# A change to a kernel

A Trainium2 kernel in raw Bass. Each change is traced through the code before it is run; then its result is given, and at the end why.

## The inputs

From the reference program:

~~~python
kernel_name = 'mk_gnn_resnorm_d1_gnn_r32_d9e19a'
~~~

The reference program's inputs, by name, type and shape:

~~~text
x: float32 [3125, 128]
src: int32 [50000]
dst: int32 [50000]
L0_gnn_q1_w: float32 [128, 256]
L0_gnn_q1_b: float32 [256]
L0_gnn_k1_w: float32 [128, 256]
L0_gnn_k1_b: float32 [256]
L0_gnn_v1_w: float32 [128, 256]
L0_gnn_v1_b: float32 [256]
L0_gnn_s1_w: float32 [128, 128]
L0_gnn_s1_b: float32 [128]
L0_gnn_q2_w: float32 [128, 256]
L0_gnn_q2_b: float32 [256]
L0_gnn_k2_w: float32 [128, 256]
L0_gnn_k2_b: float32 [256]
L0_gnn_v2_w: float32 [128, 256]
L0_gnn_v2_b: float32 [256]
L0_gnn_s2_w: float32 [128, 128]
L0_gnn_s2_b: float32 [128]
L0_gnn_lin1_w: float32 [128, 128]
L0_gnn_lin1_b: float32 [128]
L0_gnn_lin2_w: float32 [128, 128]
L0_gnn_lin2_b: float32 [128]
~~~

## The kernel

This version passes the check below. Parts that the changes do not touch are left out, as marked.

~~~python
import concourse.bass as bass
import numpy as np
from concourse import mybir
from concourse.alu_op_type import AluOpType as ALU
from contextlib import ExitStack
P = 128
NODES, EDGES, F, HEADS = 3125, 50000, 128, 2
CHUNKS = -(-EDGES // P)
BINS = -(-NODES // P)
SLOTS = BINS * P
PAD_NODE = SLOTS - 1
FULL = EDGES // P
TAIL = EDGES - FULL * P
CT = -(-CHUNKS // P)
SIZES = (26, 36, 44) + 4 * (48,) + (44, 40, 34)
STARTS = tuple(int(n) for n in np.cumsum((0,) + SIZES))
NBLK, BLK, STEPS = len(SIZES), max(SIZES), STARTS[-1]
RING = 98
# ... lines 19 to 24 left out
TAIL_SLOTS = 24
NB = 3
G = 4
BR = G * HEADS + 2
# ... lines 29 to 45 stand in the diff
BLOCK_OF = tuple(j for j in range(NBLK) for _ in range(SIZES[j]))
assert CHUNKS + BINS - 1 <= STEPS and STEPS % BC == 0 and STEPS % RB == 0
SPAN = BINS - 1
assert RING > SPAN + max(SIZES) + S_SLOTS + 1 and CHUNKS < 4 * RING
assert LATE_ROWS + 2 * (ROW_SETS - 1) < LATE_DST and LATE_MASKS + T_AHEAD + 2 <= MASK_TILE
assert LATE_MASKS + 2 + BINS <= SIZES[0] + S_SLOTS
def group(g):
    k = min(G, BINS - g * G)
    return g * G, k, k * P
def program(nc, A, out):
    f32, i32, bf16 = mybir.dt.float32, mybir.dt.int32, mybir.dt.bfloat16
    ACT = mybir.ActivationFunctionType
    AX = mybir.AxisListType.X
    x_d, src_d, dst_d = A["x"], A["src"], A["dst"]
# ... lines 60 to 62 left out
    with ctx:
        def sb(name, shape, dt=f32):
            return ctx.enter_context(nc.sbuf_tensor(name, shape, dt))
# ... lines 66 to 72 left out
        def lender(whole):
            used = [0]
            def lend(shape, dt=f32):
                n = int(np.prod(shape))
                w = n // 2 if dt == bf16 else n
                v = whole[:, used[0]:used[0] + w]
                used[0] += w
                v = v if dt == f32 else v.bitcast(dt)
                if len(shape) == 2:
                    v = v.rearrange("p (a b) -> p a b", a=shape[0])
                if len(shape) == 3:
                    v = v.rearrange("p (a b c) -> p a b c", a=shape[0], b=shape[1])
                return v
            return lend
        tmp = lender(acc[:, :, :].rearrange("p t c -> p (t c)"))
        src_i = tmp([CT, P], i32)
        dst_i = tmp([CT, P], i32)
        src_f = tmp([CT, P])
        dst_f = tmp([CT, P])
        before = tmp([CT, STEPS])
        sel = tmp([CT, STEPS])
        step_f = tmp([STEPS])
        step128 = tmp([STEPS])
        ends = sb("ends", [P, CT, ENDS])
        table_f = table[:, :, :, :].rearrange("p t a c -> p t (a c)").bitcast(f32)
        tmp = lender(table_f[:, 0:MASK_TILE, :].rearrange("p t c -> p (t c)"))
        wq = tmp([2, HEADS * F])
# ... lines 100 to 107 stand in the diff
        dl_rb = tmp([NBLK, P], bf16)[0:BLK]
        same = tmp([NBLK, P], bf16)[0:BLK]
        firsts = tmp([STEPS])[0:2]
        lasts = tmp([STEPS])[0:2]
        single = tmp([STEPS])[0:2]
        joined = tmp([STEPS])[0:2]
        bias_rows = tmp([G * F])[0:BP + BR]
        bias_top = tmp([G * F], bf16)[0:BP + BR]
        tmp = lender(table_f[:, 0:MASK_TILE, :].rearrange("p t c -> p (t c)"))
        skip = tmp([BINS, F])
        tmp = lender(table_f[:, MASK_TILE:BINS, :].rearrange("p t c -> p (t c)"))
        h_out = [tmp([G, F]) for _ in range(2)]
        tmp = lender(gathered[:, :, :].rearrange("p s c -> p (s c)"))
        u_n = [tmp([G * HEADS, F]) for _ in range(2)]
        uT = [tmp([HEADS, G * P]) for _ in range(2)]
        den = tmp([NGR, G * HEADS])
        rden = tmp([NGR, G * HEADS])
        stats = tmp([BINS, 6])
        mv = tmp([BINS, 2])
        vare = tmp([BINS])
# ... lines 128 to 136 stand in the diff
        keyprev = sb("keyprev", [P, CT])
        part128 = sb("part128", [P, 1])
        src_e = sb("src_e", [P, CT * P], i32)
        ring_f = sb("ring_f", [P, 3, CT])
        ndl_e = sb("ndl_e", [P, STEPS])
        bin_i = sb("bin_i", [1, STEPS], i32)
        tile_i = sb("tile_i", [1, STEPS, 2], i32)
        slot_i = sb("slot_i", [1, STEPS], i32)
        link = sb("link", [2, STEPS + 1])
# ... lines 146 to 148 left out
        seg_f = sb("seg_f", [BLK, NBLK, P], bf16)
        seg_b = sb("seg_b", [BLK, NBLK, P], bf16)
# ... lines 151 to 154 left out
        ones = sb("ones", [2, P])
        zeros = sb("zeros", [P, CW])
        col_f = sb("col_f", [P, P])
        col_b = sb("col_b", [P, P], bf16)
        ncol_b = sb("ncol_b", [P, P], bf16)
        part_f = sb("part_f", [P, 1])
        wv = sb("wv", [P, 2, HEADS * F])
        wskip = sb("wskip", [P, 2, F])
        bq = sb("bq", [P, 2, HEADS])
        bk = sb("bk", [P, 2, HEADS])
        bias_b = sb("bias_b", [BK, 2, G * F], bf16)
        has = sb("has", [P, 2, 3, BP])
        ratio = sb("ratio", [BK, 2, P], bf16)
        qk = sb("qk", [P, 2, CW])
        bias3 = sb("bias3", [65, 2, CW], bf16)
# ... lines 170 to 181 left out
        run_b = sb("run_b", [2, BLK + 1])
# ... lines 183 to 194 left out
        ps = ctx.enter_context(nc.psum_tensor("ps", [P, 8, 512], f32))
        bank_t = [ps[:, i, :] for i in (0, 1, 2)]
        bank_u = [ps[:, i, :] for i in (3, 4, 5)]
        bank_s, bank_r = ps[:, 6, :], ps[:, 7, :]
        bank_x = [ps[:, 0, :], ps[:, 1, :]]
        bank_h1 = ps[:, 2, :]
# ... lines 201 to 209 stand in the diff
        skip_mm skip_read
        t_mm part1 left_ready part2 part3 var_ready std_ready shift_ready y_ready y_out""".split()
        S = {n: sem(n) for n in SEMS}
        got = [sem(f"got{k}") for k in range(GQ)]
        h_saved = [sem(f"h_saved{k}") for k in range(2)]
        rows_out = [sem(f"rows_out{k}") for k in range(ROW_SETS)]
        dl_in = [sem(f"dl_in{k}") for k in range(2)]
# ... lines 217 to 225 stand in the diff
        def chain(eng, s, base=0):
            n = [0]
            def link_(ins):
# ... lines 229 to 278 left out
        def _(sp):
            three = (CT - 1) * P
            for d, t, s, pads in ((src_d, src_i, S["src_in"], S["src_pad"]), (dst_d, dst_i, S["edges_in"], S["pads_set"])):
                sp.dma_start(t[:, 0:CT - 1, :],
                             d[0:three * P].rearrange("(t p e) -> p t e", p=P, e=P)).then_inc(s, 16)
                sp.wait_ge(pads, 1)
                sp.dma_start(t[0:FULL - three, CT - 1, :],
# ... lines 286 to 303 stand in the diff
                    sp.dma_start(dl_d[STARTS[j]:STARTS[j + 1], :], dl_rb[0:SIZES[j], j, :]).then_inc(rows_out[w], 16)
            store_rows(0)
            sp.wait_ge(rows_out[0], 16 * G)
            for n in range(2):
                spread_rows(sp, n)
            for l in range(2):
                for c in range(CHUNKS):
                    n = l * CHUNKS + c
# ... lines 312 to 314 left out
                    sp.wait_ge(got[n % GQ], 16 * (n // GQ + 1))
                    sp.sem_inc(landed[l], 1)
                if l == 0:
                    for g in range(NGR):
                        t0, k, _ = group(g)
                        sp.wait_ge(S["rows_read"], g + 1)
                        sp.dma_start(h_d.rearrange("(t p) f -> p t f", p=P)[:, t0:t0 + k, :],
                                     h_out[g % 2][:, 0:k, :]).then_inc(h_saved[g % 2], 16)
            for g in range(NGR):
                t0, k, _ = group(g)
                sp.wait_ge(S["y_ready"], g + 1)
# ... lines 326 to 328 left out
                else:
                    assert k == 1
                    sp.dma_start(out[t0 * P:NODES, :], x_rows[0:NODES - t0 * P, t0, :]).then_inc(S["y_out"], 16)
            sp.wait_ge(S["y_out"], 16 * NGR)
        @block.gpsimd
        def _(pool):
            def iota(t, step, n, base_step):
                return nc.gpsimd.iota(t, [[step, n]], base=0, channel_multiplier=base_step,
                                      allow_small_or_imprecise_dtypes=True)
            nc.gpsimd.memset(src_i[:, CT - 1, :], 0).then_inc(S["src_pad"], 1)
# ... lines 339 to 346 stand in the diff
            nc.gpsimd.memset(zeros[:, :], 0.0)
            iota(chunk_f[:, :], P, CT, 1)
            iota(chunk128[:, :], P * P, CT, P)
            iota(step_f, 1, STEPS, 0)
            iota(step128, P, STEPS, 0)
            iota(part128[:, :], 0, 1, P).then_inc(S["consts_set"], 1)
            nc.gpsimd.memset(gathered[:, :, F:C1], 1.0).then_inc(S["ones_set"], 1)
            for l, rows in enumerate((x_d, h_d)):
                if l == 1:
                    for k in range(2):
                        pool.wait_ge(h_saved[k], 16 * len(range(k, NGR, 2)))
                    nc.gpsimd.memset(gathered[:, :, F:C1], 1.0).then_inc(S["ones_set"], 1)
                for c in range(CHUNKS):
                    n = l * CHUNKS + c
                    if l == 0 and c in (0, P):
                        pool.wait_ge(S["prep_copied" if c else "src_e_ready"], 1)
                    if c >= RING:
                        pool.wait_ge(S["u_ready"], l * STEPS + c - RING + SPAN + 1)
                    if n >= GQ:
                        pool.wait_ge(got[n % GQ], 16 * (n // GQ))
                    nc.gpsimd.indirect_dma_start(
                        out=gathered[:, c % RING, 0:F], out_offset=None, in_=rows[:, :],
                        in_offset=bass.IndirectOffsetOnAxis(ap=src_e[:, c:c + 1], axis=0),
# ... lines 370 to 407 stand in the diff
                nc.scalar.copy(xT[:, t0 * P:t0 * P + w], bank_x[g % 2][:, 0:w]).then_inc(S["xT_ready"], 1)
            def split(l, k):
                n = l * BINS + k
                if k < BINS:
                    if l == 0 and k == MASK_TILE:
                        act.wait_ge(S["masks_ready"], 1)
                        for w in range(ROW_SETS):
                            act.wait_ge(rows_out[w], 16 * len(range(G * w, min(G * (w + 1), NBLK))))
# ... lines 416 to 421 stand in the diff
                    act.wait_ge(S["left_ready"], n)
                    nc.scalar.copy(table[:, k - 1, 1, :], left[:, (n - 1) % 2, :]).then_inc(S["part2"], 1)
            def scan(l, j, piece):
                s, r = l * NBLK + j, SIZES[j]
                if piece == 0:
                    act.wait_ge(S["row_tp"], s + 1)
                    nc.scalar.copy(a_row[0:r, :, :].rearrange("p h e -> p (h e)"),
# ... lines 429 to 433 left out
                if piece == 8:
                    act.wait_ge(S["off_tp"], s + 1)
                    nc.scalar.copy(below[:, j % 2, :, 0:r], bank_s[:, 256:256 + 2 * r].rearrange("p (h e) -> p h e", h=HEADS)
                                   ).then_inc(S["below_ready"], 1)
# ... lines 438 to 443 stand in the diff
                    last = nc.scalar.copy(bias_b[BP * part:BP * part + BR, l, :], bias_rows[BP * l:BP * l + BR, :])
                if part < 2:
                    last = nc.scalar.copy(bias_top, bias_rows)
                last.then_inc(S["bias_top_ready"], 1)
            def spread_ahead(l, a):
                n = l * per_layer + a // BC + 2
                if n < 2 * per_layer:
                    act.wait_ge(S["hot_t_ready"], n - 1)
                    if l == 0 and n < per_layer:
                        w = BLOCK_OF[(n + 1) * BC - 1] // G
                        if w != BLOCK_OF[n * BC - 1] // G:
                            act.wait_ge(rows_out[w], 16 * len(range(G * w, min(G * (w + 1), NBLK))))
                    spread_rows(act, n)
            def far_apart(l, c):
                if l * STEPS + c >= UN:
                    act.wait_ge(S["whot_ready"], l * STEPS + c - UN + 1)
                nc.scalar.activation(apart[:, c % UN, :], col_b[:, :], ACT.Square,
                                     bias=ndl_e[:, c:c + 1]).then_inc(S["apart_act"], 1)
            def weigh(l, c):
                n, j = l * STEPS + c, BLOCK_OF[c]
                if c == STARTS[j]:
                    act.wait_ge(S["below_ready"], l * NBLK + j + 1)
                if by_dve[c]:
                    act.wait_ge(S["apart_dve"], made(l, c, True))
                else:
                    act.wait_ge(S["apart_act"], made(l, c, False))
                if n >= UN:
                    act.wait_ge(S["u_ready"], n - UN + 1)
                for h in range(HEADS):
                    o = c - STARTS[j]
                    last = nc.scalar.activation(whot[:, c % UN, h, :], apart[:, c % UN, :], ACT.Exp, scale=FAR,
                                                bias=below[:, j % 2, h, o:o + 1])
                last.then_inc(S["whot_ready"], 1)
            for l in range(2):
                for k in range(T_AHEAD + 1):
                    split(l, k)
                for t, (a, s, cs) in enumerate(slots()):
# ... lines 481 to 491 left out
                    if k is not None and 0 <= k < BINS:
                        if l == 0 and k == 0:
                            act.wait_ge(S["masks_ready"], 1)
                        nc.scalar.copy(acc[:, k, :], zeros[:, :]).then_inc(S["acc_clear"], 1)
# ... lines 496 to 502 left out
                for g in range(NGR + 3):
                    if g < NGR:
# ... lines 505 to 510 left out
                        nc.scalar.copy(uT[g % 2][:, 0, 0:w], bank_x[g % 2][:, 0:w]).then_inc(S["uT0_ready"], 1)
                        if l == 1:
                            nc.scalar.copy(uT[g % 2][:, 1, 0:w], bank_h1[:, 0:w]).then_inc(S["uT1_ready"], 1)
                    if l == 0 and 2 <= g < NGR + 2:
# ... lines 515 to 517 left out
                        nc.scalar.copy(xT[:, t0 * P:t0 * P + w], bank_b[:, 0:w]).then_inc(S["hT_ready"], 1)
# ... lines 519 to 522 left out
                    if l == 1 and g >= 3:
                        t0, k, _ = group(g - 3)
                        act.wait_ge(S["shift_ready"], g - 2)
                        for t in range(t0, t0 + k):
                            last = nc.scalar.activation(x_rows[:, t, :], x_rows[:, t, :], ACT.Identity,
                                                        scale=rstd[:, t:t + 1], bias=shift[:, t:t + 1])
                        last.then_inc(S["y_ready"], 1)
        @block.tensor
        def _(pe):
            PE = mybir.EngineType.PE
            pe.wait_ge(S["ident_ready"], 1)
# ... lines 534 to 558 stand in the diff
                    pe.wait_ge(S["xT_ready"], g - 1)
                for t in range(k):
# ... lines 561 to 570 stand in the diff
                    pe.wait_ge(S["weights_tp_copied"], m - 1)
# ... lines 572 to 595 stand in the diff
                    pe.wait_ge(S["prep_copied"], PREP)
                    nc.tensor.matmul(bank_r[:, 0:STEPS], ones[0:1, :], firsts[0:1], start=True, stop=True
                                     ).then_inc(S["first_mm"], 1)
            def make_t(l, k):
                n = l * BINS + k
                if l == 0 and k == 0:
                    pe.wait_ge(S["qk_ready"], 4)
                    pe.wait_ge(S["bias_ready"], 1)
# ... lines 604 to 609 stand in the diff
                    pe.wait_ge(S["left_ready"], n - NB + 1)
                nc.tensor.matmul(bank_u[n % NB][:, 0:CW], xT[:, k * P:(k + 1) * P], qk[:, l, :], start=True, stop=False)
                nc.tensor.matmul(bank_u[n % NB][:, 0:CW], ones_b[:, :], bias3[:, l, :],
                                 start=False, stop=True).then_inc(S["t_mm"], 1)
# ... lines 614 to 619 stand in the diff
                    last = nc.tensor.matmul(bank_x[g % 2][:, t * P:(t + 1) * P], xT[:, (t0 + t) * P:(t0 + t + 1) * P],
                                            wskip[:, l, :], start=True, stop=True)
                last.then_inc(S["skip_mm"], 1)
            def step_t(l, t, b, count):
                n = l * STEPS + t
                if t % BC == 0:
                    pe.wait_ge(S["hot_t_ready"], n // BC + 1)
                if n >= NB:
                    pe.wait_ge(S["alpha_ready"], n - NB + 1)
# ... lines 629 to 633 left out
                last.then_inc(S["t_ready"], 1)
            def step_u(l, c, slot):
# ... lines 636 to 638 left out
                pe.wait_ge(S["whot_ready"], n + 1)
# ... lines 640 to 644 left out
            def scan(l, j, piece):
                s, r = l * NBLK + j, SIZES[j]
                if piece == 0:
                    pe.wait_ge(S["alpha_ready"], l * STEPS + STARTS[j + 1])
# ... lines 649 to 673 left out
            for l in range(2):
# ... lines 675 to 677 left out
                for t, (a, s, cs) in enumerate(slots()):
                    if l == 0:
                        late_prepare(a)
                    if a is not None:
                        if a + T_AHEAD + 2 < BINS:
# ... lines 683 to 688 stand in the diff
                            if k % RB == RB - LOAD_AHEAD and k + LOAD_AHEAD < STEPS:
                                b_next = tiles_of(PE, k + LOAD_AHEAD)
                            if k < BINS:
                                pe.wait_ge(S["part3"], l * BINS + k + 1)
# ... lines 693 to 749 left out
        def _(dve):
            DVE = mybir.EngineType.DVE
            V = nc.vector
# ... lines 753 to 758 stand in the diff
            dve.wait_ge(S["src_tp"], 1)
            V.tensor_copy(src_e[:, 0:P], bank_t[0][:, 0:P]).then_inc(S["src_e_ready"], 1)
            def copied(r, ins):
                ins.then_inc(S["prep_copied"], 1)
# ... lines 763 to 839 stand in the diff
                    dve.wait_ge(S["part1"], n + 1)
                    if n >= 2:
                        dve.wait_ge(S["part3"], n - 1)
                    V.tensor_tensor(left[:, n % 2, :], bank_u[n % NB][:, 0:CW], table[:, k, 0, :],
                                    ALU.subtract).then_inc(S["left_ready"], 1)
                if k >= 1:
                    dve.wait_ge(S["part2"], n)
                    V.tensor_tensor(table[:, k - 1, 2, :], left[:, (n - 1) % 2, :], table[:, k - 1, 1, :],
                                    ALU.subtract).then_inc(S["part3"], 1)
            def penalty(o, i):
                return V.tensor_scalar(o, i, 1.0, BIG, ALU.subtract, ALU.mult)
            def masks():
# ... lines 852 to 864 left out
                step(penalty(carry_b[:, :], rev(joined)))
            def first_hots():
                dve.wait_ge(S["first_mm"], 1)
                for j in range(NBLK):
                    last = V.tensor_scalar(first_hot[:, j:j + 1], bank_r[:, STARTS[j]:STARTS[j] + 1], part_f[:, 0:1], None,
# ... lines 870 to 875 stand in the diff
                for part in range(2):
                    if a == LATE_BIAS[part] + 1:
                        dve.wait_ge(S["bias_top_ready"], part + 1)
# ... lines 879 to 885 stand in the diff
                    masks()
                if a == LATE_MASKS + 1:
                    first_hots()
            def one_hot_t(q):
                dve.wait_ge(dl_in[q % 2], 16 * (q // 2 + 1))
                V.tensor_scalar(hot_t[:, q % 2, :, :].rearrange("p k e -> p (k e)"), dl_bc[:, q % 2, :],
                                part_f[:, 0:1], None, ALU.is_equal).then_inc(S["hot_t_ready"], 1)
            def step_alpha(l, t, slot):
                n, j = l * STEPS + t, BLOCK_OF[t]
                if n >= 2:
                    dve.wait_ge(S["alpha_ready"], n - 1)
                dve.wait_ge(S["t_ready"], n + 1)
# ... lines 898 to 902 left out
                last.then_inc(S["alpha_ready"], 1)
            def far_apart(l, c):
                n = l * STEPS + c
                if n >= UN:
                    dve.wait_ge(S["whot_ready"], n - UN + 1)
                V.tensor_scalar(apart[:, c % UN, :], ncol_b[:, :], ndl_e[:, c:c + 1], None,
                                ALU.not_equal).then_inc(S["apart_dve"], 1)
            def read_skip(l, g):
# ... lines 911 to 915 left out
                else:
                    rows = x_rows[:, t0:t0 + k, :]
                    V.tensor_tensor(rows, rows, product, ALU.add).then_inc(S["skip_read"], 1)
            def step_add(l, c, b):
# ... lines 920 to 924 left out
                V.tensor_tensor(bin_acc, bank_u[n % NB][:, 0:CW], bin_acc, ALU.add).then_inc(S["u_added"], 1)
            def scan(l, j, piece):
                s = l * NBLK + j
                ln = chain(dve, S["scan_step"], s * SCAN_LINKS + {1: 0, 3: 1, 5: 4, 6: 6, 7: 7}.get(piece, 0))
                p0, r = STARTS[j], SIZES[j]
# ... lines 930 to 936 left out
                if piece == 3:
# ... lines 938 to 944 left out
                    V.tensor_tensor(link_m[:, 1, 0:r], run_b[:, BLK - r + 1:BLK + 1], linkneg[:, p0 + 1:p0 + r + 1],
                                    ALU.add).then_inc(S["link_m_ready"], 1)
                    ln(V.scalar_tensor_tensor(out=drop[:, 0:1], in0=run_b[:, BLK - r:BLK - r + 1], scalar=run_f[:, 0:1],
                                              in1=run_f[:, 0:1], op0=ALU.max, op1=ALU.subtract))
                    V.tensor_tensor(drop[:, 1:2], drop[:, 0:1], link[:, p0:p0 + 1], ALU.mult).then_inc(S["drop_ready"], 1)
                    ln(V.tensor_copy(run_f[:, 0:1], run_f[:, r:r + 1]))
                if piece == 5:
# ... lines 952 to 954 left out
                    V.tensor_scalar(shrink_d[:, :], ident[0:2, 0:2], shrink[:, 0:1], None,
                                    ALU.mult).then_inc(S["shrink_d_ready"], 1)
# ... lines 957 to 967 left out
                if piece == 7:
                    dve.wait_ge(S["factor_mm"], s + 1)
                    ln(V.tensor_scalar(shrink_1[:, :], bank_r[:, 300:302], 1.0, None, ALU.subtract))
                    V.tensor_scalar(factor[:, :], shrink_1[:, :], first_hot[:, j:j + 1], 1.0,
                                    ALU.mult, ALU.add).then_inc(S["scan_step"], 1)
            def rescale(l, j, b):
                s = l * NBLK + j
                dve.wait_ge(S["scan_step"], (s + 1) * SCAN_LINKS)
                if s > 0:
                    dve.wait_ge(S["u_added"], l * STEPS + STARTS[j])
# ... lines 978 to 983 left out
            for l in range(2):
# ... lines 985 to 991 left out
                for t, (a, s, cs) in enumerate(slots()):
# ... lines 993 to 1008 left out
                    for c in cs:
                        if c == 0:
                            dve.wait_ge(S["acc_clear"], (l + 1) * BINS)
# ... lines 1012 to 1029 left out
                def normalise(g):
# ... lines 1031 to 1042 left out
                    V.tensor_tensor(u_n[g % 2][:, 0:2 * k, :], sums[:, :, 0:F],
                                    r.rearrange("p (t o) -> p t o", o=1).to_broadcast([P, 2 * k, F]),
                                    ALU.mult).then_inc(S["un_ready"], 1)
                normalise(0)
                for g in range(NGR + 3):
# ... lines 1048 to 1055 left out
                    if 2 <= g < NGR + 2:
# ... lines 1057 to 1059 left out
                        if l == 0:
# ... lines 1061 to 1063 left out
                            V.tensor_tensor(h_out[q % 2][:, 0:k, :], skip[:, t0:t0 + k, :],
                                            bank_p[q % 2][:, 0:w].rearrange("p (t f) -> p t f", t=k),
                                            ALU.add).then_inc(S["rows_read"], 1)
                        else:
                            rows = x_rows[:, t0:t0 + k, :]
                            V.tensor_tensor(rows, rows, bank_p[q % 2][:, 0:w].rearrange("p (t f) -> p t f", t=k),
                                            ALU.add).then_inc(S["rows_read"], 1)
# ... lines 1071 to 1077 left out
                            V.tensor_scalar(vare[:, t0:t0 + k], mv[:, t0:t0 + k, 1], EPS_LN, None,
                                            ALU.add).then_inc(S["var_ready"], 1)
# ... lines 1080 to 1103 left out
~~~

## The check

Each version is built for the chip and then run in the instruction-level simulator with its race detector on. The run must end, and the outputs must be finite and agree with the reference within bounds. A version can fail by a data race, a semaphore race, a deadlock, NaN or inf, wrong values, a read of memory that it has not written, or a refusal by the build. The simulator fills memory that was never written with NaN and refuses most reads of bytes that still belong to an earlier tile.

## Change 1, to the kernel above

~~~diff
--- before.py
+++ after.py
@@ -29,17 +29,21 @@
 BP = 32
 BK = 2 * BP + BR
 ENDS = 97
-MASK_TILE = 12
+LATE_TILE, MASK_TILE = 10, 12
 PE_AHEAD = 1
 SKIP_SLOT, SKIP_EVERY = 5, 3
 T_AHEAD = 2
-LATE_ROWS, LATE_DST, LATE_MASKS = 1, 6, 7
+LATE_ENDS, LATE_ROWS, LATE_DST, LATE_MASKS = 1, 1, 6, 7
+LATE_BIAS_2, LATE_SKIP = 3, 5
 LATE_BIAS = (2, 4, 6)
 EARLY_CHUNKS = 8
 NGR = -(-BINS // G)
 C1 = F + 1
 CW = HEADS * C1
 ROW_SETS = -(-NBLK // G)
+BANDS = tuple((P * t, min(P * t + P + BINS, STEPS)) for t in range(CT))
+CUTS = sorted({n for band in BANDS for n in band})
+REGIONS = tuple((a, b, tuple(t for t, (lo, hi) in enumerate(BANDS) if lo <= a and b <= hi)) for a, b in zip(CUTS, CUTS[1:]))
 BIG = 1e30
 EPS_LN = 1e-5
 FAR = -1e4
@@ -100,8 +104,11 @@
         wk = tmp([2, HEADS * F])
         wqT = tmp([4, F])
         wkT = tmp([4, C1])
+        bq_wide = tmp([4, P])
+        below_one = tmp([P])
+        corner = tmp([P])
+        tmp = lender(table_f[:, LATE_TILE:MASK_TILE, :].rearrange("p t c -> p (t c)"))
         wlin = tmp([2, F])
-        bq_wide = tmp([P])
         qk_bias = tmp([2, CW])
         tmp = lender(table_f[:, MASK_TILE:BINS, :].rearrange("p t c -> p (t c)"))
         dl_r = tmp([NBLK, P])[0:BLK]
@@ -128,9 +135,7 @@
         std = tmp([BINS])
         rstd = tmp([BINS])
         shift = tmp([BINS])
-        prev_i = sb("prev_i", [P, CT], i32)
         lastbin_i = sb("lastbin_i", [P, CT], i32)
-        prevbin_i = sb("prevbin_i", [P, CT], i32)
         chunk_f = sb("chunk_f", [P, CT])
         chunk128 = sb("chunk128", [P, CT])
         key = sb("key", [P, CT])
@@ -201,9 +206,9 @@
         bank_p = [ps[:, 3, :], ps[:, 4, :]]
         bank_b = ps[:, 5, :]
         bank_w = ps[:, 7, :]
-        SEMS = """src_pad pads_set frame_set consts_set src_in edges_in src_ready src_tp src_e_ready x_in weights_in dve_step ident_ready sel_ready prep_mm
+        SEMS = """src_pad pads_set frame_set consts_set src_in edges_in src_ready src_tp src_e_ready x_in wqk_in weights_in dve_step ident_ready key_ready key_mm sel_ready columns_ready ends_mm ends_read rows_set frames_set prep_mm
         prep_copied rb_ready first_mm masks_ready ones_set bias_top_ready bias_rest weights_tp weights_tp_copied wk_bias
-        bq_ready qk_mm qk_ready bias_ready hot_t_ready t_ready alpha_ready apart_act apart_dve whot_ready
+        bq_ready qk_mm qk_ready bias_ready wskip_ready hot_t_ready t_ready alpha_ready apart_act apart_dve whot_ready
         u_ready u_added row_tp row_ready ends_ready m_end_ready m_end_tp link_m_ready link_tp drop_ready
         shrink_ready shrink_d_ready factor_mm off_ready off_tp below_ready scan_step acc_clear
         x_tp xT_ready un_ready node_step uT_tp uT0_ready uT1_ready projected rows_read h_tp hT_ready
@@ -217,9 +222,10 @@
         landed = [sem(f"landed{l}") for l in range(2)]
         banks = [bank_s, bank_r]
         block = ctx.enter_context(nc.Block())
-        N_EDGE_DMA = 3 + CT
-        N_WEIGHT_DMA = 2 * (5 + 2 + G + 2)
-        PREP = 3 + ROW_SETS
+        N_EDGE_DMA = 3
+        N_QK_DMA = 2 * (2 + 2)
+        N_WEIGHT_DMA = 2 * (3 + G + 2)
+        PREP = 2 + ROW_SETS
         NAMES = [("q1", "q2"), ("k1", "k2"), ("v1", "v2"), ("s1", "s2"), ("lin1", "lin2")]
         AHEAD = {"ACT": 2, "DVE": 3}
         SCAN_LINKS = 9
@@ -286,18 +292,22 @@
                              d[three * P:FULL * P].rearrange("(p e) -> p e", e=P)).then_inc(s, 16)
                 sp.dma_start(t[FULL - three:FULL - three + 1, CT - 1, 0:TAIL],
                              d[FULL * P:EDGES].rearrange("(p e) -> p e", p=1)).then_inc(s, 16)
-            sp.wait_ge(S["pads_set"], 3)
-            with nc.allow_non_contiguous_dma(reason="one value of each chunk"):
-                lastcol = dst_d[0:FULL * P].rearrange("(c e) -> c e", e=P)[:, P - 1:P]
-                sp.dma_start(prev_i[1:P, 0:1], lastcol[0:P - 1, :]).then_inc(S["edges_in"], 16)
-                for t in range(1, CT):
-                    n = min(P, CHUNKS - t * P)
-                    sp.dma_start(prev_i[0:n, t:t + 1],
-                                 lastcol[t * P - 1:t * P - 1 + n, :]).then_inc(S["edges_in"], 16)
+            sp.wait_ge(S["pads_set"], 2)
             sp.dma_start(x_rows[:, 0:BINS - 1, :],
                          x_d[0:(BINS - 1) * P, :].rearrange("(t p) f -> p t f", p=P)).then_inc(S["x_in"], 16)
             sp.dma_start(x_rows[0:NODES - (BINS - 1) * P, BINS - 1, :],
                          x_d[(BINS - 1) * P:NODES, :]).then_inc(S["x_in"], 16)
+            sp.wait_ge(S["pads_set"], 3)
+            for l in range(2):
+                def bias(n):
+                    return A[f"L0_gnn_{NAMES[n][l]}_b"]
+                for t in range(G):
+                    sp.dma_start(bias_rows[BP * l + HEADS * t:BP * l + HEADS * (t + 1), t * F:(t + 1) * F],
+                                 bias(2).rearrange("(h k) -> h k", h=HEADS)).then_inc(S["weights_in"], 16)
+                for n in (3, 4):
+                    sp.dma_start(bias_rows[BP * l + BR - 5 + n:BP * l + BR - 4 + n, :].rearrange("o (t k) -> o t k", t=G),
+                                 bias(n).rearrange("(o a k) -> o a k", o=1, a=1).to_broadcast([1, G, F])
+                                 ).then_inc(S["weights_in"], 16)
             def store_rows(w):
                 sp.wait_ge(S["rb_ready"], w + 1)
                 for j in range(G * w, min(G * (w + 1), NBLK)):
@@ -339,8 +349,6 @@
             iota(col_f[:, :], 1, P, 0)
             iota(part_f[:, :], 0, 1, 1).then_inc(S["frame_set"], 1)
             nc.gpsimd.memset(dst_i[:, CT - 1, :], PAD_NODE).then_inc(S["pads_set"], 1)
-            nc.gpsimd.memset(prev_i[:, 0:1], 0)
-            nc.gpsimd.memset(prev_i[:, 1:CT], PAD_NODE).then_inc(S["pads_set"], 1)
             nc.gpsimd.memset(x_rows[:, BINS - 1, :], 0.0).then_inc(S["pads_set"], 1)
             nc.gpsimd.memset(bias_rows, 0.0).then_inc(S["pads_set"], 1)
             nc.gpsimd.memset(ends[:, :, :], 0.0)
@@ -370,38 +378,34 @@
                     ).then_inc(got[n % GQ], 16)
         @block.scalar
         def _(act):
-            for l in range(2):
-                for n, t in enumerate((wq, wk, wv, wskip, wlin)):
-                    act.dma_start(t[:, l, :], A[f"L0_gnn_{NAMES[n][l]}_w"][:, :]).then_inc(S["weights_in"], 16)
-            act.wait_ge(S["pads_set"], 4)
             with nc.allow_non_contiguous_dma(reason="biases as columns"):
                 for l in range(2):
-                    def bias(n):
-                        return A[f"L0_gnn_{NAMES[n][l]}_b"]
-                    for n, t in enumerate((bq, bk)):
-                        act.dma_start(t[:, l, :], bias(n).rearrange("(h k) -> k h", h=HEADS)).then_inc(S["weights_in"], 16)
-                    for t in range(G):
-                        act.dma_start(bias_rows[BP * l + HEADS * t:BP * l + HEADS * (t + 1), t * F:(t + 1) * F],
-                                      bias(2).rearrange("(h k) -> h k", h=HEADS)).then_inc(S["weights_in"], 16)
-                    for n in (3, 4):
-                        act.dma_start(bias_rows[BP * l + BR - 5 + n:BP * l + BR - 4 + n, :].rearrange("o (t k) -> o t k", t=G),
-                                      bias(n).rearrange("(o a k) -> o a k", o=1, a=1).to_broadcast([1, G, F])
-                                      ).then_inc(S["weights_in"], 16)
+                    for n, t, b in ((0, wq, bq), (1, wk, bk)):
+                        act.dma_start(t[:, l, :], A[f"L0_gnn_{NAMES[n][l]}_w"][:, :]).then_inc(S["wqk_in"], 16)
+                        act.dma_start(b[:, l, :], A[f"L0_gnn_{NAMES[n][l]}_b"].rearrange("(h k) -> k h", h=HEADS)
+                                      ).then_inc(S["wqk_in"], 16)
+            for l in range(2):
+                for n, t in ((2, wv), (3, wskip), (4, wlin)):
+                    act.dma_start(t[:, l, :], A[f"L0_gnn_{NAMES[n][l]}_w"][:, :]).then_inc(S["weights_in"], 16)
+            act.wait_ge(S["wqk_in"], 16 * N_QK_DMA)
+            nc.scalar.copy(wkT[:, :, F], bk[:, :, :].rearrange("p l h -> p (l h)")).then_inc(S["wk_bias"], 1)
+            for m in range(4):
+                nc.scalar.copy(bq_wide[:, m, :], bq[:, m // 2, m % 2:m % 2 + 1].to_broadcast([P, P])).then_inc(S["bq_ready"], 1)
             for m in range(4):
                 act.wait_ge(S["weights_tp"], m + 1)
                 nc.scalar.copy(wqT[:, m, :], bank_t[m % 2][:, 0:F])
                 nc.scalar.copy(wkT[:, m, 0:F], bank_t[m % 2][:, F:2 * F]).then_inc(S["weights_tp_copied"], 1)
             def row_set(w):
-                act.wait_ge(S["prep_copied"], w + 3)
+                act.wait_ge(S["prep_copied"], w + 2)
                 nc.scalar.copy(dl_rb[:, G * w:min(G * (w + 1), NBLK), :],
                                dl_r[:, G * w:min(G * (w + 1), NBLK), :]).then_inc(S["rb_ready"], 1)
-            row_set(0)
             for m in range(4):
                 l, h = divmod(m, 2)
                 act.wait_ge(S["qk_mm"], m + 1)
                 nc.scalar.mul(qk[:, l, h * C1:(h + 1) * C1], bank_u[m % 2][:, 0:C1], F ** -0.5)
                 nc.scalar.mul(qk_bias[:, l, h * C1:(h + 1) * C1], bank_u[m % 2][:, 256:256 + C1],
                               F ** -0.5).then_inc(S["qk_ready"], 1)
+            row_set(0)
             for g in range(NGR):
                 t0, k, w = group(g)
                 act.wait_ge(S["x_tp"], g + 1)
@@ -416,6 +420,9 @@
                     if l == 1 and k == MASK_TILE:
                         for i in range(2):
                             act.wait_ge(h_saved[i], 16 * len(range(i, NGR, 2)))
+                    if l == 0 and k == LATE_TILE:
+                        act.wait_ge(S["bias_ready"], 2)
+                        act.wait_ge(S["wskip_ready"], 1)
                     act.wait_ge(S["t_mm"], n + 1)
                     nc.scalar.copy(table[:, k, 0, :], bank_u[n % NB][:, 0:CW]).then_inc(S["part1"], 1)
                 if k >= 1:
@@ -438,6 +445,7 @@
             def split_bias(part):
                 if part == 0:
                     act.wait_ge(S["weights_in"], 16 * N_WEIGHT_DMA)
+                    act.wait_ge(S["frames_set"], 1)
                 else:
                     act.wait_ge(S["bias_rest"], part)
                 for l in range(2):
@@ -534,25 +542,31 @@
             pe.wait_ge(S["src_ready"], 1)
             nc.tensor.transpose(bank_t[0][:, 0:P], src_f[:, 0, :], ident[:, :]).then_inc(S["src_tp"], 1)
             def prepare(r):
-                if r >= 2:
-                    pe.wait_ge(S["prep_copied"], r - 1)
-                b = banks[r % 2]
+                b = banks[max(r - 1, 0) % 2]
                 if r == 0:
                     pe.wait_ge(S["src_ready"], 2)
                     for t in range(1, CT):
                         last = nc.tensor.transpose(b[:, t * P:(t + 1) * P], src_f[:, t, :], ident[:, :])
-                elif r in (1, PREP - 1):
-                    src = ends if r == 1 else dst_f
-                    for t in range(CT):
-                        last = nc.tensor.matmul(b[0:ENDS if r == 1 else P, 0:STEPS], src[:, t, :], sel[:, t, :],
-                                                start=(t == 0), stop=(t == CT - 1))
                 else:
-                    for j in range(G * (r - 2), min(G * (r - 1), NBLK)):
-                        for t in range(CT):
-                            last = nc.tensor.matmul(b[0:SIZES[j], (j % G) * P:(j % G + 1) * P],
-                                                    sel[:, t, STARTS[j]:STARTS[j + 1]], dst_f[:, t, :],
-                                                    start=(t == 0), stop=(t == CT - 1))
+                    pe.wait_ge(S["prep_copied"], max(r - 1, 1))
+                    if r == 2:
+                        pe.wait_ge(S["ends_read"], 1)
+                    if r == PREP - 1:
+                        last = by_steps(b[0:P], dst_f)
+                    else:
+                        for j in range(G * (r - 1), min(G * r, NBLK)):
+                            ts = [t for t, (lo, hi) in enumerate(BANDS) if lo < STARTS[j + 1] and STARTS[j] < hi]
+                            for t in ts:
+                                last = nc.tensor.matmul(b[0:SIZES[j], (j % G) * P:(j % G + 1) * P],
+                                                        sel[:, t, STARTS[j]:STARTS[j + 1]], dst_f[:, t, :],
+                                                        start=(t == ts[0]), stop=(t == ts[-1]))
                 last.then_inc(S["prep_mm"], 1)
+            def by_steps(o, rows):
+                for p0, p1, ts in REGIONS:
+                    for t in ts:
+                        last = nc.tensor.matmul(o[:, p0:p1], rows[:, t, :], sel[:, t, p0:p1],
+                                                start=(t == ts[0]), stop=(t == ts[-1]))
+                return last
             def x_tiles(g):
                 t0, k, w = group(g)
                 if g >= 2:
@@ -561,10 +575,11 @@
                     last = nc.tensor.transpose(bank_x[g % 2][:, t * P:(t + 1) * P], x_rows[:, t0 + t, :], ident[:, :])
                 last.then_inc(S["x_tp"], 1)
             prepare(0)
-            pe.wait_ge(S["sel_ready"], 1)
-            prepare(1)
+            pe.wait_ge(S["key_ready"], 1)
+            nc.tensor.matmul(bank_u[2][:, 0:CT], below_one, key[:, :], start=True, stop=False)
+            nc.tensor.matmul(bank_u[2][:, 1:CT], corner, key[:, 0:CT - 1], start=False, stop=True).then_inc(S["key_mm"], 1)
             pe.wait_ge(S["src_e_ready"], 1)
-            pe.wait_ge(S["weights_in"], 16 * N_WEIGHT_DMA)
+            pe.wait_ge(S["wqk_in"], 16 * N_QK_DMA)
             for m in range(4):
                 l, h = divmod(m, 2)
                 if m >= 2:
@@ -572,24 +587,28 @@
                 nc.tensor.transpose(bank_t[m % 2][:, 0:F], wq[:, l, h * F:(h + 1) * F], ident[:, :])
                 nc.tensor.transpose(bank_t[m % 2][:, F:2 * F], wk[:, l, h * F:(h + 1) * F],
                                     ident[:, :]).then_inc(S["weights_tp"], 1)
-            prepare(2)
             pe.wait_ge(S["wk_bias"], 1)
             for m in range(4):
                 l, h = divmod(m, 2)
+                if m == 2:
+                    pe.wait_ge(S["sel_ready"], 1)
+                    prepare(1)
                 pe.wait_ge(S["weights_tp_copied"], m + 1)
                 if m >= 2:
                     pe.wait_ge(S["qk_ready"], m - 1)
                 nc.tensor.matmul(bank_u[m % 2][:, 0:C1], wqT[:, m, :], wkT[:, m, :], start=True, stop=True)
                 pe.wait_ge(S["bq_ready"], m + 1)
-                nc.tensor.matmul(bank_u[m % 2][:, 256:256 + C1], bq_wide, wkT[:, m, :],
+                nc.tensor.matmul(bank_u[m % 2][:, 256:256 + C1], bq_wide[:, m, :], wkT[:, m, :],
                                  start=True, stop=True).then_inc(S["qk_mm"], 1)
+            pe.wait_ge(S["columns_ready"], 1)
+            by_steps(bank_r[0:ENDS], ends).then_inc(S["ends_mm"], 1)
             pe.wait_ge(S["x_in"], 32)
             for g in range(NGR):
                 x_tiles(g)
             def late_prepare(a):
                 for w in range(1, ROW_SETS):
                     if a == LATE_ROWS + 2 * (w - 1):
-                        prepare(2 + w)
+                        prepare(1 + w)
                 if a == LATE_DST - 1:
                     prepare(PREP - 1)
                 if a == LATE_MASKS:
@@ -604,6 +623,7 @@
                 if k % G == 0:
                     pe.wait_ge(S[("xT_ready", "hT_ready")[l]], k // G + 1)
                 if k == 0 and l == 1:
+                    pe.wait_ge(S["bias_ready"], 2)
                     pe.wait_ge(S["rows_read"], NGR)
                     pe.wait_ge(S["hT_ready"], NGR)
                 if n >= NB:
@@ -614,6 +634,9 @@
             def make_skip(l, g):
                 t0, k, _ = group(g)
                 pe.wait_ge(S["alpha_ready"], (l + 1) * STEPS)
+                if l == 0 and g == 0:
+                    pe.wait_ge(S["wskip_ready"], 1)
+                    pe.wait_ge(S["weights_in"], 16 * N_WEIGHT_DMA)
                 if g >= 2:
                     pe.wait_ge(S["skip_read"], l * NGR + g - 1)
                 for t in range(k):
@@ -683,6 +706,7 @@
                             make_t(l, a + T_AHEAD + 2)
                         for k in range(a + PE_AHEAD if a else 0, min(a + PE_AHEAD + 1, STEPS)):
                             if k == 0:
+                                pe.wait_ge(S["rows_set"], 1)
                                 b = tiles_of(PE, 0)
                             elif k % RB == 0:
                                 b = b_next
@@ -753,6 +777,9 @@
             step = chain(dve, S["dve_step"])
             dve.wait_ge(S["frame_set"], 1)
             V.tensor_scalar(ident[:, :], col_f[:, :], part_f[:, 0:1], None, ALU.is_equal).then_inc(S["ident_ready"], 1)
+            V.tensor_scalar(below_one, col_f[:, :], part_f[:, 0:1], 1.0, ALU.subtract, ALU.is_equal)
+            V.tensor_scalar(corner, col_f[:, :], part_f[:, 0:1], 1.0 - P, ALU.subtract, ALU.is_equal)
+            V.memset(sel, 0.0)
             dve.wait_ge(S["src_in"], 16 * 3)
             V.tensor_copy(src_f[:, 0, :], src_i[:, 0, :]).then_inc(S["src_ready"], 1)
             V.tensor_copy(src_f[:, 1:CT, :], src_i[:, 1:CT, :]).then_inc(S["src_ready"], 1)
@@ -763,77 +790,72 @@
             dve.wait_ge(S["prep_mm"], 1)
             copied(0, V.tensor_copy(src_e[:, P:CT * P], bank_s[:, P:CT * P]))
             dve.wait_ge(S["consts_set"], 1)
+            dve.wait_ge(S["edges_in"], 16 * N_EDGE_DMA)
+            step(V.tensor_scalar(lastbin_i[:, :], dst_i[:, :, P - 1], 7, None, ALU.arith_shift_right))
+            V.scalar_tensor_tensor(out=key[:, :], in0=lastbin_i[:, :], scalar=1.0, in1=chunk_f[:, :],
+                                   op0=ALU.add, op1=ALU.add).then_inc(S["key_ready"], 1)
+            dve.wait_ge(S["key_ready"], 1)
+            for t in range(CT):
+                V.tensor_scalar(dst_f[:, t, :], dst_i[:, t, :], chunk128[:, t:t + 1], None, ALU.add)
+            for t, (lo, hi) in enumerate(BANDS):
+                V.tensor_scalar(before[:, t, lo:hi], step_f[:, lo:hi], key[:, t:t + 1], None, ALU.is_lt)
+            dve.wait_ge(S["key_mm"], 1)
+            step(V.tensor_copy(keyprev[:, :], bank_u[2][:, 0:CT]))
+            for t, (lo, hi) in enumerate(BANDS):
+                last = V.scalar_tensor_tensor(out=sel[:, t, lo:hi], in0=step_f[:, lo:hi], scalar=keyprev[:, t:t + 1],
+                                              in1=before[:, t, lo:hi], op0=ALU.is_ge, op1=ALU.mult)
+            last.then_inc(S["sel_ready"], 1)
+            step(V.tensor_scalar(ring_f[:, 0, :], chunk_f[:, :], float(CHUNKS - 1), None, ALU.min))
+            step(V.tensor_scalar(ring_f[:, 1, :], ring_f[:, 0, :], float(RING), None, ALU.is_ge))
+            for m in (2, 3):
+                step(V.scalar_tensor_tensor(out=ring_f[:, 2 - m % 2, :], in0=ring_f[:, 0, :], scalar=float(m * RING),
+                                            in1=ring_f[:, 1 + m % 2, :], op0=ALU.is_ge, op1=ALU.add))
+            V.tensor_copy(ends[:, :, 0:2], dst_f[:, :, 0:1].to_broadcast([P, CT, 2]))
+            V.tensor_copy(ends[:, :, 32:34], dst_f[:, :, P - 1:P].to_broadcast([P, CT, 2]))
+            V.tensor_copy(ends[:, :, 64], chunk_f[:, :])
+            V.scalar_tensor_tensor(out=ends[:, :, 96], in0=ring_f[:, 1, :], scalar=-float(RING), in1=ring_f[:, 0, :],
+                                   op0=ALU.mult, op1=ALU.add).then_inc(S["columns_ready"], 1)
             V.memset(dl_r, 0.0)
             step(V.memset(ones_b[:, :], 0.0))
             for k in (0, 32, 64):
                 V.memset(ones_b[k:k + 1, :], 1.0)
-            V.memset(bias_b[:, :, :], 0.0)
-            step(V.memset(has[:, :, :, :], 0.0))
-            V.memset(has[:, :, :, BR - 2:BR], 1.0)
-            dve.wait_ge(S["edges_in"], 16 * N_EDGE_DMA)
-            V.tensor_scalar(lastbin_i[:, :], dst_i[:, :, P - 1], 7, None, ALU.arith_shift_right)
-            V.tensor_scalar(prevbin_i[:, :], prev_i[:, :], 7, None, ALU.arith_shift_right)
-            step(V.tensor_scalar(ring_f[:, 0, :], chunk_f[:, :], float(CHUNKS - 1), None, ALU.min))
-            V.tensor_scalar(ring_f[:, 1, :], ring_f[:, 0, :], float(RING), None, ALU.is_ge)
-            V.tensor_tensor(key[:, :], lastbin_i[:, :], chunk_f[:, :], ALU.add)
-            V.scalar_tensor_tensor(out=keyprev[:, :], in0=prevbin_i[:, :], scalar=-1.0, in1=chunk_f[:, :],
-                                   op0=ALU.add, op1=ALU.add)
-            for t in range(CT):
-                last = V.tensor_scalar(dst_f[:, t, :], dst_i[:, t, :], chunk128[:, t:t + 1], None, ALU.add)
-            step(last)
-            for m in (2, 3):
-                last = V.scalar_tensor_tensor(out=ring_f[:, 2 - m % 2, :], in0=ring_f[:, 0, :], scalar=float(m * RING),
-                                              in1=ring_f[:, 1 + m % 2, :], op0=ALU.is_ge, op1=ALU.add)
-                step(last)
-            for t in range(CT):
-                last = V.tensor_scalar(before[:, t, :], step_f, key[:, t:t + 1], None, ALU.is_le)
-            step(last)
-            V.tensor_copy(ends[:, :, 0:2], dst_f[:, :, 0:1].to_broadcast([P, CT, 2]))
-            V.tensor_copy(ends[:, :, 32:34], dst_f[:, :, P - 1:P].to_broadcast([P, CT, 2]))
-            V.tensor_copy(ends[:, :, 64], chunk_f[:, :])
-            V.scalar_tensor_tensor(out=ends[:, :, 96], in0=ring_f[:, 1, :], scalar=-float(RING), in1=ring_f[:, 0, :],
-                                   op0=ALU.mult, op1=ALU.add)
-            for t in range(CT):
-                last = V.scalar_tensor_tensor(out=sel[:, t, :], in0=step_f, scalar=keyprev[:, t:t + 1],
-                                              in1=before[:, t, :], op0=ALU.is_gt, op1=ALU.mult)
-            last.then_inc(S["sel_ready"], 1)
-            V.tensor_copy(col_b[:, :], col_f[:, :])
-            V.tensor_scalar(ncol_b[:, :], col_f[:, :], -1.0, None, ALU.mult)
-            V.memset(ones[:, :], 1.0)
-            V.memset(run_b[:, :], -BIG)
-            V.memset(link[:, :], 0.0)
-            V.memset(seg_f[:, :, 0:1], 0.0)
-            V.memset(seg_b[:, :, 0:1], 0.0)
-            dve.wait_ge(S["weights_in"], 16 * N_WEIGHT_DMA)
-            V.tensor_copy(wkT[:, :, F], bk[:, :, :].rearrange("p l h -> p (l h)")).then_inc(S["wk_bias"], 1)
-            V.tensor_copy(bq_wide, bq[:, 0, 0:1].to_broadcast([P, P])).then_inc(S["bq_ready"], 1)
-            dve.wait_ge(S["prep_mm"], 2)
-            V.tensor_tensor(bin_i[:, :], step_f[0:1], bank_r[64:65, 0:STEPS], ALU.subtract)
-            V.tensor_tensor(tile_i[:, :, 0], step_f[0:1], bank_r[64:65, 0:STEPS], ALU.subtract)
-            V.tensor_scalar(tile_i[:, :, 1], bank_r[64:65, 0:STEPS], float(CHUNKS - 1), 1.0, ALU.min, ALU.add)
-            V.tensor_copy(slot_i[:, :], bank_r[96:97, 0:STEPS])
-            V.tensor_tensor(firsts, bank_r[0:2, 0:STEPS], step128[0:2], ALU.subtract)
-            copied(1, V.tensor_tensor(lasts, bank_r[32:34, 0:STEPS], step128[0:2], ALU.subtract))
             def row_set(w):
-                dve.wait_ge(S["prep_mm"], w + 3)
+                dve.wait_ge(S["prep_mm"], w + 2)
                 for j in range(G * w, min(G * (w + 1), NBLK)):
                     last = V.tensor_scalar(dl_r[0:SIZES[j], j, :],
                                            banks[w % 2][0:SIZES[j], (j % G) * P:(j % G + 1) * P],
                                            part128[0:SIZES[j], 0:1], float(STARTS[j] * P), ALU.subtract, ALU.subtract)
                 copied(2 + w, last)
             row_set(0)
-            for m in range(1, 4):
-                dve.wait_ge(S["qk_mm"], m)
-                V.tensor_copy(bq_wide, bq[:, m // 2, m % 2:m % 2 + 1].to_broadcast([P, P])
-                              ).then_inc(S["bq_ready"], 1)
-            V.tensor_tensor(wskip[:, :, :], wskip[:, :, :], wlin[:, :, :], ALU.add)
-            dve.wait_ge(S["qk_ready"], 4)
-            step(V.tensor_copy(bias3[0:65, :, :], qk_bias[0:65]))
-            step(V.tensor_tensor(qk_bias[0:65], qk_bias[0:65], bias3[0:65, :, :], ALU.subtract))
-            V.tensor_copy(bias3[32:33, :, :], qk_bias[32:33])
-            step(V.tensor_copy(bias3[64:65, :, :], qk_bias[64:65]))
-            step(V.tensor_tensor(qk_bias[64:65], qk_bias[64:65], bias3[64:65, :, :], ALU.subtract))
-            V.tensor_copy(bias3[64:65, :, :], qk_bias[64:65]).then_inc(S["bias_ready"], 1)
+            V.tensor_copy(col_b[:, :], col_f[:, :])
+            V.tensor_scalar(ncol_b[:, :], col_f[:, :], -1.0, None, ALU.mult)
+            V.memset(ones[:, :], 1.0)
+            def bias_parts(l):
+                wide, row = slice(0, 65), lambda k: slice(k, k + 1)
+                step(V.tensor_copy(bias3[wide, l, :], qk_bias[wide, l, :]))
+                step(V.tensor_tensor(qk_bias[wide, l, :], qk_bias[wide, l, :], bias3[wide, l, :], ALU.subtract))
+                V.tensor_copy(bias3[row(32), l, :], qk_bias[row(32), l, :])
+                step(V.tensor_copy(bias3[row(64), l, :], qk_bias[row(64), l, :]))
+                step(V.tensor_tensor(qk_bias[row(64), l, :], qk_bias[row(64), l, :], bias3[row(64), l, :], ALU.subtract))
+                V.tensor_copy(bias3[row(64), l, :], qk_bias[row(64), l, :]).then_inc(S["bias_ready"], 1)
+            dve.wait_ge(S["qk_ready"], 2)
+            bias_parts(0)
+            dve.wait_ge(S["ends_mm"], 1)
+            step(V.tensor_tensor(tile_i[:, :, 0], step_f[0:1], bank_r[64:65, 0:STEPS], ALU.subtract))
+            V.tensor_scalar(tile_i[:, :, 1], bank_r[64:65, 0:STEPS], float(CHUNKS - 1), 1.0, ALU.min, ALU.add)
+            V.tensor_copy(slot_i[:, :], bank_r[96:97, 0:STEPS]).then_inc(S["rows_set"], 1)
+            dve.wait_ge(S["rows_set"], 1)
+            def read_ends():
+                V.tensor_tensor(firsts, bank_r[0:2, 0:STEPS], step128[0:2], ALU.subtract)
+                V.tensor_tensor(lasts, bank_r[32:34, 0:STEPS], step128[0:2], ALU.subtract).then_inc(S["ends_read"], 1)
+                step(V.tensor_copy(bin_i[:, :], tile_i[:, :, 0]))
+                V.memset(run_b[:, :], -BIG)
+                V.memset(link[:, :], 0.0)
+                V.memset(seg_f[:, :, 0:1], 0.0)
+                V.memset(seg_b[:, :, 0:1], 0.0)
+                V.memset(bias_b[:, :, :], 0.0)
+                step(V.memset(has[:, :, :, :], 0.0))
+                V.memset(has[:, :, :, BR - 2:BR], 1.0).then_inc(S["frames_set"], 1)
             def split(l, k):
                 n = l * BINS + k
                 if k < BINS:
@@ -870,6 +892,14 @@
                                            ALU.is_equal)
                 last.then_inc(S["masks_ready"], 1)
             def late_prepare(a):
+                if a == LATE_ENDS:
+                    read_ends()
+                if a == LATE_BIAS_2:
+                    dve.wait_ge(S["qk_ready"], 4)
+                    bias_parts(1)
+                if a == LATE_SKIP:
+                    dve.wait_ge(S["weights_in"], 16 * N_WEIGHT_DMA)
+                    V.tensor_tensor(wskip[:, :, :], wskip[:, :, :], wlin[:, :, :], ALU.add).then_inc(S["wskip_ready"], 1)
                 for w in range(1, ROW_SETS):
                     if a == LATE_ROWS + 2 * w - 1:
                         row_set(w)
@@ -879,7 +909,7 @@
                         V.tensor_tensor(bias_rows, bias_rows, bias_top, ALU.subtract).then_inc(S["bias_rest"], 1)
                 if a == LATE_DST:
                     dve.wait_ge(S["prep_mm"], PREP)
-                    copied(PREP - 1, V.tensor_tensor(ndl_e[:, :], step128, banks[(PREP - 1) % 2][:, 0:STEPS],
+                    copied(PREP - 1, V.tensor_tensor(ndl_e[:, :], step128, banks[(PREP - 2) % 2][:, 0:STEPS],
                                                      ALU.subtract))
                 if a == LATE_MASKS:
                     dve.wait_ge(S["prep_copied"], PREP)
~~~

### Trace

1. Hunks in order.
 - Constants: LATE_TILE 10, LATE_ENDS 1, LATE_BIAS_2 3, LATE_SKIP 5; BANDS, CUTS, REGIONS.
 - Lenders: `bq_wide` becomes [4, P]; `below_one` and `corner` are new; `wlin` and `qk_bias` move to table tiles 10 and 11.
 - `prev_i` and `prevbin_i` go; semaphores are added; N_EDGE_DMA, N_QK_DMA, N_WEIGHT_DMA and PREP change.
 - SP: the previous-chunk DMAs go, the `bias_rows` DMAs arrive, pads waits become 2 and 3.
 - Pool: the two `prev_i` memsets go.
 - ACT: `wqk_in` loads first, ACT makes `wkT` bias columns and `bq_wide`; `row_set(0)` moves later; split gains waits at k = 10; `split_bias` waits `frames_set`.
 - PE: banded `prepare` and `by_steps`, the key matmuls in bank 5, reordered preparation, new waits in `make_t`, `make_skip` and before `tiles_of`.
 - DVE: keys, bands, `ends` columns, `bias_parts`, `read_ends`, `late_prepare`; bank index for `ndl_e`.

2. Sizes. CHUNKS = 391, BINS = 25, CT = 4, STEPS = 26+36+44+192+44+40+34 = 416, NBLK = 10, ROW_SETS = 3, so PREP = 5. BANDS are (0,153), (128,281), (256,409), (384,416). REGIONS are 0–128 {0}, 128–153 {0,1}, 153–256 {1}, 256–281 {1,2}, 281–384 {2}, 384–409 {2,3}, 409–416 {3}. No region is empty.

3. Do the bands cover every selected step? Chunk c selects `keyprev <= step < key`, with key = c + 1 + lastbin and keyprev the key of c−1. Tile t therefore uses steps 128t to 128t+127+24 = 128t+151, below 128t+153. Last trip: chunk 390 has padded column 127, bin 24, key 415; chunk 391 takes step 415; chunk 392 starts at 416. Every step has one chunk, equal to the old `> c + prevbin - 1` and `<= c + lastbin`.

4. Is `keyprev` right? `below_one` is 1 where col − part = 1, so output row m receives key[m−1] and row 0 receives 0, which chunk 0 needs. `corner` is 1 at part 127, col 0, so row 0 of column t receives key[127, t−1]; the second matmul writes columns 1:CT with `start=False`. The first set those bits, so the second adds; the Trainium skill (PSUM) states this. Column 0 never sees `stop=True`, but the skill says that flag has no observable effect on hardware. Integers this small are exact in fp32.

5. Are those operands ordered? `below_one` and `corner` precede `key_ready` on DVE; PE waits for it. DVE reads `bank_u[2]` after `key_mm`. The next writer of bank 5, `make_t` n = 2, comes after PE's `sel_ready` wait, which is raised after the read. DVE also waits `key_ready` before using `key` as a scalar, a same-engine hazard the skill warns about.

6. Unwritten `before` and `sel`? `before` is read only over its own band. `V.memset(sel, 0.0)` fills the rest, which the row matmuls need: block 3 (106–154) takes t = 0 and 1, and `sel[:, 1, 106:128]` is zero. Memset and band writes are separated by `step(...)` on lastbin, so they do not overlap.

7. Start flags in one bank. `by_steps` runs each region from start to stop before the next begins. A later start clears the quadrant's bits, not data, and no earlier region adds again. Rows with four blocks per bank behave likewise.

8. Banks and counts of `prepare`. r = 0, 1 use bank_s, r = 2 bank_r, r = 3 bank_s, r = 4 bank_r. DVE reads `banks[w % 2]` for w = 0, 1, 2: s, r, s, and `(PREP - 2) % 2` = 1, bank_r. `prep_copied` reaches 1 at copy 0, 2, 3, 4 at the row sets, 5 at `ndl_e`. PE waits 1, 1, 2, 3 for r = 1..4. r = 2 also waits `ends_read`, so bank_r is not overwritten before firsts and lasts. ACT's `w + 2` matches; `prep_mm` totals 5.

9. Semaphore totals. `edges_in` gets three dst DMAs, 48. `wqk_in` gets 8 DMAs. `weights_in` gets 6 from ACT and 12 from SP, 18 = 2*(3+4+2). Every wait is for the full total, so no mixture can satisfy one early. `pads_set` goes dst 1, x_rows 2, bias_rows 3; SP waits 2 before x and 3 before `bias_rows`.

10. Lender space. Each table tile is 387 fp32 by 3 × 258 bf16, if the third index is the one used by part 3. The first lender uses 512+512+512+516+512+128+128 = 2820, below 3870. The second uses 256 + 516 = 772 of 774.

11. Are tiles 10 and 11 overwritten early? `bias_parts(1)` at slot 3 reads `qk_bias` and slot 5 reads `wlin`. ACT waits `bias_ready` 2 and `wskip_ready` at `k == LATE_TILE`, before the first part-0 copy there. Tiles 0–9 are overwritten only after `t_mm`, behind all PE reads of `wqT`, `wkT`, `bq_wide` and `corner`. That closes it.

12. Can the prologue lock? PE: `key_mm` needs DVE only; transposes need `wqk_in`; m = 0, 1 need ACT's `wk_bias`, `bq_ready` and copies, all ahead of `row_set(0)`. At m = 2, `sel_ready` needs `key_mm`, already issued; `prepare(1)` needs `prep_copied` 1, made earlier. ACT's `row_set(0)` waits for DVE, which waits `prep_mm` 2, `qk_ready` 2 and `ends_mm`, none behind ACT's x copies. No cycle.

13. Can the slots lock? PE at a = 1 waits `ends_read`, from DVE at a = 1, which needs only `ends_mm`. PE at a = 0 issued steps 0 and 1 already, so DVE's slot 0 is not starved. ACT `split_bias(0)` at 2 needs `frames_set` from DVE slot 1; DVE slot 3 needs its `bias_top_ready`. `prepare(3)` at 3 and `prepare(4)` at 5 need row sets of slots 0 and 2. The waits all point backwards.

14. Bias layers. `bias_parts(0)` waits `qk_ready` 2, which covers m = 0, 1 of l = 0. `make_t` for l = 1 waits `bias_ready` 2. The unused rows of `bias3` are written over 0:65 and meet zero rows of `ones_b`.

15. Moved reads. PE now waits `rows_set` before `tiles_of(PE, 0)`, covering `tile_i` and `slot_i`; DVE waits it too. `bin_i` is now written in `read_ends`, slot 1; its register loads are in left-out lines. Its uses are `rescale` and `step_add`, about slot 26 or later, but the load position is not printed. `run_b`, `link`, `seg_*` and `has` are used by masks at 7, scans after block 0, or later, following the slot-1 memsets on DVE.

16. Legality. ACT's broadcast copy reads a [P, 1] column with step 0 and writes SBUF. The moved SP bias DMAs have contiguous last dims, so leaving the non-contiguous allowance costs nothing. `make_skip` waits `weights_in` and `wskip_ready` before reading `wskip`.

17. Weighing: no printed line gives a fault. The riskiest new access is bank_r holding the `ends` result until slot 1, closed by `pe.wait_ge(S["ends_read"], 1)`. The residue is the unseen load of `bin_i`. The forecast is a pass.

Verdict before the run: it passes the check (chance of passing: 84 in 100).

### Result

The version passed the check. It also gave the right result on a Trainium2 chip.

## Why change 1 passed

A near version read memory that it had not written, or went out of bounds:

~~~text
RuntimeError: Attempt to read data for psum tensor ps (id: 1) accessed memory that's partially uninitialized
~~~

From that version to this one:

~~~diff
--- before.py
+++ after.py
@@ -910,5 +910,5 @@
                 if a == LATE_DST:
                     dve.wait_ge(S["prep_mm"], PREP)
-                    copied(PREP - 1, V.tensor_tensor(ndl_e[:, :], step128, banks[(PREP - 1) % 2][:, 0:STEPS],
+                    copied(PREP - 1, V.tensor_tensor(ndl_e[:, :], step128, banks[(PREP - 2) % 2][:, 0:STEPS],
                                                      ALU.subtract))
                 if a == LATE_MASKS:
~~~

One place where this change can break is the PSUM bank of the last preparation. `PREP` falls from `3 + ROW_SETS` = 6 to `2 + ROW_SETS` = 5, and `prepare` now picks `b = banks[max(r - 1, 0) % 2]`. The last call, r = 4, therefore writes `banks[1]`, which is bank_r, through `by_steps(b[0:P], dst_f)`: all 128 partitions, columns 0 to 415. DVE reads `banks[(PREP - 2) % 2][:, 0:STEPS]`, also bank_r, after `dve.wait_ge(S["prep_mm"], PREP)`.

The near version kept `banks[(PREP - 1) % 2]`. That was bank_r when PREP was 6; with 5 it is bank_s. The printed writers of bank_s before that read are r = 0 (columns 128 to 511), r = 1 (blocks 0 to 3) and r = 3 (blocks 8 and 9). In columns 0 to 127 only blocks 0 and 8 write, 26 and 40 partitions. Partitions 40 to 127 there were never written, which fits "partially uninitialized"; the message names only `ps`, so this region is likely rather than printed.

The rule comes from the code: the reader's parity must follow both the new count and the writer's shifted index. The refusal of unwritten memory is the check's rule. The row sets agree too: r = w + 1 gives `banks[w % 2]`.

The trace in hindsight. The forecast was right. Step 8 decided it: it gives bank_r for r = 4 and for `(PREP - 2) % 2`. Step 17 ranks `ends_read` as riskiest, whereas the near run broke at the `ndl_e` read that step 8 had closed.

Three inexact phrases. Step 12, "`key_mm` needs DVE only", holds for PE's own wait alone: DVE first waits `consts_set` from Pool and `edges_in` from SP's DMAs. Step 13, "need row sets of slots 0 and 2": `row_set(0)` stands in DVE's prologue; only `row_set(1)` is in slot 2. Step 12 also puts `qk_ready` 2 and `ends_mm` behind ACT's `row_set(0)`, but DVE's `row_set(0)` raises `prep_copied` to 2 before DVE reaches those two waits, so of the three only `prep_mm` 2 counts there. None of these opens a cycle.

Step 15's load of `bin_i` and "about slot 26" rested on left-out lines; step 13's ACT slot placement and step 6's `step` did too. The pass shows no fault from these in the simulator, and the correct chip result agrees.

To carry over. When a change drops one round from work that alternates between two PSUM banks, recompute the bank index of every writer and reader with the new count, the last round included.
